# First trip of the GpSimd gather and scatter-add loops and of VectorE's dense loop written out ahead of the loop

A Trainium2 kernel in raw Bass, reviewed for correctness before it was run.

## The reference

~~~python
import numpy as np
import jax
import jax.numpy as jnp
def _softmax(x, axis=-1):
    return jax.nn.softmax(x, axis=axis)
def _gelu(x):
    return jax.nn.gelu(x, approximate=True)
def _silu(x):
    return jax.nn.silu(x)
def _sigmoid(x):
    return jax.nn.sigmoid(x)
def _layernorm(x, axis=-1, eps=1e-05):
    m = jnp.mean(x, axis=axis, keepdims=True)
    v = jnp.var(x, axis=axis, keepdims=True)
    return (x - m) / jnp.sqrt(v + eps)
def _scatter_add(tgt, idx, src, axis=0):
    return tgt.at[idx].add(src)
def _segment_sum(src, seg, n):
    return jax.ops.segment_sum(src, seg, n)
kernel_name = 'mk_gnn_preln_d2_gnn_r64_58d3a8'
def setup_inputs(seed: int=0):
    np.random.seed(seed)
    _w = jnp.asarray
    def _rec_inputs():
        import jax
        import jax.numpy as jnp
        _gk = jax.random.key(seed)
        x = -0.0005121 + 1.001 * jax.random.normal(jax.random.fold_in(_gk, 1), (100000, 32), jnp.float32)
        src = jax.random.randint(jax.random.fold_in(_gk, 2), (50000,), 0, 100000, jnp.int32)
        dst = jnp.minimum((100000 * jax.random.uniform(jax.random.fold_in(_gk, 3), (50000,)) ** 2.0).astype(jnp.int32), 99999)
        _o = jnp.argsort(dst, stable=True)
        src = src[_o]
        dst = dst[_o]
        edge_attr_3 = 0.000549083 + 1.00031 * jax.random.normal(jax.random.fold_in(_gk, 12), (50000, 3), jnp.float32)
        edge_attr_32 = -9.77346e-05 + 0.999888 * jax.random.normal(jax.random.fold_in(_gk, 13), (50000, 32), jnp.float32)
        edge_attr_5 = -0.000325185 + 1.00005 * jax.random.normal(jax.random.fold_in(_gk, 14), (50000, 5), jnp.float32)
        edge_weight1 = 0.000452788 + 0.999756 * jax.random.normal(jax.random.fold_in(_gk, 16), (50000, 1), jnp.float32)
        return (x, src, dst, edge_attr_3, edge_attr_32, edge_attr_5, edge_weight1)
    x, src, dst, edge_attr_3, edge_attr_32, edge_attr_5, edge_weight1 = _rec_inputs()
    def _L0_gnn_setup():
        import jax, jax.numpy as jnp
        import numpy as np
        import math
        M = 8
        COMBOS = [(0, 0, 0), (0, 1, 1), (1, 0, 1), (1, 1, 0), (1, 1, 1), (2, 1, 1)]
        def _cg_coeff(j1, m1, j2, m2, j3, m3):
            if m3 != m1 + m2:
                return 0.0
            f = math.factorial
            vmin = max(0, j2 - j3 - m1, j1 + m2 - j3)
            vmax = min(j1 + j2 - j3, j1 - m1, j2 + m2)
            pref = (2 * j3 + 1) * f(j3 + j1 - j2) * f(j3 - j1 + j2) * f(j1 + j2 - j3) / f(j1 + j2 + j3 + 1)
            pref *= f(j3 + m3) * f(j3 - m3) * f(j1 - m1) * f(j1 + m1) * f(j2 - m2) * f(j2 + m2)
            s = 0.0
            for v in range(vmin, vmax + 1):
                s += (-1) ** v / (f(v) * f(j1 + j2 - j3 - v) * f(j1 - m1 - v) * f(j2 + m2 - v) * f(j3 - j2 + m1 + v) * f(j3 - j1 - m2 + v))
            return math.sqrt(pref) * s
        def _su2_cg(l1, l2, l3):
            C = np.zeros((2 * l1 + 1, 2 * l2 + 1, 2 * l3 + 1), dtype=np.complex128)
            for m1 in range(-l1, l1 + 1):
                for m2 in range(-l2, l2 + 1):
                    m3 = m1 + m2
                    if -l3 <= m3 <= l3:
                        C[m1 + l1, m2 + l2, m3 + l3] = _cg_coeff(l1, m1, l2, m2, l3, m3)
            return C
        def _qmat(l):
            q = np.zeros((2 * l + 1, 2 * l + 1), dtype=np.complex128)
            for m in range(-l, 0):
                q[l + m, l + abs(m)] = 1 / np.sqrt(2)
                q[l + m, l - abs(m)] = -1j / np.sqrt(2)
            q[l, l] = 1.0
            for m in range(1, l + 1):
                q[l + m, l + abs(m)] = (-1) ** m / np.sqrt(2)
                q[l + m, l - abs(m)] = 1j * (-1) ** m / np.sqrt(2)
            return (-1j) ** l * q
        def _so3_cg(l1, l2, l3):
            C = np.einsum('ij,kl,mn,ikn->jlm', _qmat(l1), _qmat(l2), np.conj(_qmat(l3)).T, _su2_cg(l1, l2, l3))
            assert np.abs(C.imag).max() < 1e-06
            C = C.real
            return C / np.linalg.norm(C)
        CG = {c: jnp.asarray(_so3_cg(*c), dtype=jnp.float32) for c in COMBOS}
        N, E = (100000, 25000)
        ks = jax.random.split(jax.random.key(seed), 6)
        return {'node_irreps': jax.random.normal(ks[0], (N, 4 * M), jnp.float32), 'edge_index': jax.random.randint(ks[1], (2, E), 0, N, dtype=jnp.int32), 'sh0': jax.random.normal(ks[2], (E, 1), jnp.float32), 'sh1': jax.random.normal(ks[3], (E, 3), jnp.float32), 'sh2': jax.random.normal(ks[4], (E, 5), jnp.float32), 'W': jax.random.normal(ks[5], (len(COMBOS), M, M), jnp.float32)}
    _L0_gnn_all = _L0_gnn_setup()
    _L0_gnn_in = {k: v for k, v in _L0_gnn_all.items() if k in ('W',)}
    del _L0_gnn_all
    def _L1_gnn_setup():
        import jax, jax.numpy as jnp
        import numpy as np
        N_NODES = 50000
        N_EDGES = 25000
        D_FEAT = 32
        key = jax.random.key(seed)
        k1, k2, k3, k4 = jax.random.split(key, 4)
        node_feat = jax.random.normal(k1, (N_NODES, D_FEAT), dtype=jnp.float32)
        edge_feat = jax.random.normal(k2, (N_EDGES, D_FEAT), dtype=jnp.float32)
        eps = jnp.zeros((1,), dtype=jnp.float32)
        src = jax.random.randint(k3, (N_EDGES,), 0, N_NODES, dtype=jnp.int64)
        dst = jax.random.randint(k4, (N_EDGES,), 0, N_NODES, dtype=jnp.int64)
        return {'node_feat': node_feat, 'edge_feat': edge_feat, 'eps': eps, 'src': src, 'dst': dst}
    _L1_gnn_all = _L1_gnn_setup()
    _L1_gnn_in = {k: v for k, v in _L1_gnn_all.items() if k in ('eps',)}
    del _L1_gnn_all
    return {'x': x, 'src': src, 'dst': dst, 'edge_attr_3': edge_attr_3, 'edge_attr_32': edge_attr_32, 'edge_attr_5': edge_attr_5, 'edge_weight1': edge_weight1, 'L0_gnn_W': _L0_gnn_in['W'], 'L1_gnn_eps': _L1_gnn_in['eps']}
def reference(x, src, dst, edge_attr_3, edge_attr_32, edge_attr_5, edge_weight1, L0_gnn_W, L1_gnn_eps):
    import jax
    import jax.numpy as jnp
    def _L0_gnn_ref(node_irreps, edge_index, sh0, sh1, sh2, W):
        import jax, jax.numpy as jnp
        import numpy as np
        import math
        M = 8
        COMBOS = [(0, 0, 0), (0, 1, 1), (1, 0, 1), (1, 1, 0), (1, 1, 1), (2, 1, 1)]
        def _cg_coeff(j1, m1, j2, m2, j3, m3):
            if m3 != m1 + m2:
                return 0.0
            f = math.factorial
            vmin = max(0, j2 - j3 - m1, j1 + m2 - j3)
            vmax = min(j1 + j2 - j3, j1 - m1, j2 + m2)
            pref = (2 * j3 + 1) * f(j3 + j1 - j2) * f(j3 - j1 + j2) * f(j1 + j2 - j3) / f(j1 + j2 + j3 + 1)
            pref *= f(j3 + m3) * f(j3 - m3) * f(j1 - m1) * f(j1 + m1) * f(j2 - m2) * f(j2 + m2)
            s = 0.0
            for v in range(vmin, vmax + 1):
                s += (-1) ** v / (f(v) * f(j1 + j2 - j3 - v) * f(j1 - m1 - v) * f(j2 + m2 - v) * f(j3 - j2 + m1 + v) * f(j3 - j1 - m2 + v))
            return math.sqrt(pref) * s
        def _su2_cg(l1, l2, l3):
            C = np.zeros((2 * l1 + 1, 2 * l2 + 1, 2 * l3 + 1), dtype=np.complex128)
            for m1 in range(-l1, l1 + 1):
                for m2 in range(-l2, l2 + 1):
                    m3 = m1 + m2
                    if -l3 <= m3 <= l3:
                        C[m1 + l1, m2 + l2, m3 + l3] = _cg_coeff(l1, m1, l2, m2, l3, m3)
            return C
        def _qmat(l):
            q = np.zeros((2 * l + 1, 2 * l + 1), dtype=np.complex128)
            for m in range(-l, 0):
                q[l + m, l + abs(m)] = 1 / np.sqrt(2)
                q[l + m, l - abs(m)] = -1j / np.sqrt(2)
            q[l, l] = 1.0
            for m in range(1, l + 1):
                q[l + m, l + abs(m)] = (-1) ** m / np.sqrt(2)
                q[l + m, l - abs(m)] = 1j * (-1) ** m / np.sqrt(2)
            return (-1j) ** l * q
        def _so3_cg(l1, l2, l3):
            C = np.einsum('ij,kl,mn,ikn->jlm', _qmat(l1), _qmat(l2), np.conj(_qmat(l3)).T, _su2_cg(l1, l2, l3))
            assert np.abs(C.imag).max() < 1e-06
            C = C.real
            return C / np.linalg.norm(C)
        CG = {c: jnp.asarray(_so3_cg(*c), dtype=jnp.float32) for c in COMBOS}
        N, E = (node_irreps.shape[0], edge_index.shape[1])
        src = node_irreps[edge_index[0]]
        feats = {0: src[:, :M][:, :, None], 1: src[:, M:].reshape(E, M, 3)}
        sh = {0: sh0, 1: sh1, 2: sh2}
        msg = {0: jnp.zeros((E, M, 1), node_irreps.dtype), 1: jnp.zeros((E, M, 3), node_irreps.dtype)}
        for idx, (le, ln, lo) in enumerate(COMBOS):
            base = jnp.einsum('ijk,ei,emj->emk', CG[le, ln, lo], sh[le], feats[ln])
            msg[lo] = msg[lo] + jnp.einsum('io,eik->eok', W[idx], base)
        tgt = edge_index[1]
        agg0 = jax.ops.segment_sum(msg[0].reshape(E, M), tgt, num_segments=N)
        agg1 = jax.ops.segment_sum(msg[1].reshape(E, 3 * M), tgt, num_segments=N)
        return jnp.concatenate([agg0, agg1], axis=1)
    def _L1_gnn_ref(node_feat, edge_feat, eps, src, dst):
        import jax, jax.numpy as jnp
        import numpy as np
        N_NODES = 50000
        N_EDGES = 25000
        D_FEAT = 32
        m = jax.nn.relu(node_feat[src] + edge_feat)
        neigh = jax.ops.segment_sum(m, dst, num_segments=node_feat.shape[0])
        return (1.0 + eps[0]) * node_feat + neigh
    edge_index = jnp.stack([src, dst])
    h = jnp.maximum(_layernorm(x, axis=-1), 0.0)
    x = x + _L0_gnn_ref(h, edge_index, edge_weight1, edge_attr_3, edge_attr_5, L0_gnn_W)
    h = jnp.maximum(_layernorm(x, axis=-1), 0.0)
    x = x + _L1_gnn_ref(h, edge_attr_32, L1_gnn_eps, src, dst)
    return x
_drawn_inputs = setup_inputs
def setup_inputs(seed=0):
    import zlib
    import numpy as np
    out = dict(_drawn_inputs(seed))
    spreads = {}
    factors = {}
    for name, (base, spread) in spreads.items():
        noise = np.random.default_rng([zlib.crc32(name.encode()), seed]).standard_normal(out[name].shape)
        drawn = base * np.exp(spread * noise) if base else spread * noise
        out[name] = jnp.asarray(drawn.astype(out[name].dtype))
    for name, factor in factors.items():
        out[name] = (out[name] * factor).astype(out[name].dtype)
    return out
~~~

## The kernel before

This version passed the check below.

~~~python
import math
from contextlib import ExitStack
import numpy as np
import concourse.bass as bass
import concourse.mybir as mybir
P = 128
NODES, FEAT, EDGES = 100000, 32, 50000
MULT = 8
SPH = 9
EPS_LN = 1e-5
PAIRS_PER_CHUNK = 7
CHUNK = 2 * PAIRS_PER_CHUNK
CHUNKS_PER_BODY = 2
BODY = CHUNK * CHUNKS_PER_BODY
BODY_PAIRS = BODY // 2
BODIES = -(-EDGES // (P * BODY))
TILES = BODIES * BODY
PAIRS = TILES // 2
SPARE = NODES
PAD_DST = NODES + 2 * P
DENSE_ROWS = 56
DENSE_STEPS = 2 * -(-(PAD_DST + 1) // (2 * P * DENSE_ROWS))
ROWS_PER_PART = DENSE_STEPS * DENSE_ROWS
TABLE = P * ROWS_PER_PART
AHEAD = {1: 2, 2: 6}
COMBOS = [(0, 0, 0), (0, 1, 1), (1, 0, 1), (1, 1, 0), (1, 1, 1), (2, 1, 1)]
def clebsch_gordan():
    f = math.factorial
    def coefficient(j1, m1, j2, m2, j3, m3):
        if m3 != m1 + m2:
            return 0.0
        low = max(0, j2 - j3 - m1, j1 + m2 - j3)
        high = min(j1 + j2 - j3, j1 - m1, j2 + m2)
        pref = (2 * j3 + 1) * f(j3 + j1 - j2) * f(j3 - j1 + j2) * f(j1 + j2 - j3) / f(j1 + j2 + j3 + 1)
        pref *= f(j3 + m3) * f(j3 - m3) * f(j1 - m1) * f(j1 + m1) * f(j2 - m2) * f(j2 + m2)
        s = 0.0
        for v in range(low, high + 1):
            s += (-1) ** v / (f(v) * f(j1 + j2 - j3 - v) * f(j1 - m1 - v) * f(j2 + m2 - v)
                              * f(j3 - j2 + m1 + v) * f(j3 - j1 - m2 + v))
        return math.sqrt(pref) * s
    def su2(l1, l2, l3):
        c = np.zeros((2 * l1 + 1, 2 * l2 + 1, 2 * l3 + 1), dtype=np.complex128)
        for m1 in range(-l1, l1 + 1):
            for m2 in range(-l2, l2 + 1):
                if -l3 <= m1 + m2 <= l3:
                    c[m1 + l1, m2 + l2, m1 + m2 + l3] = coefficient(l1, m1, l2, m2, l3, m1 + m2)
        return c
    def real_basis(l):
        q = np.zeros((2 * l + 1, 2 * l + 1), dtype=np.complex128)
        for m in range(-l, 0):
            q[l + m, l + abs(m)] = 1 / np.sqrt(2)
            q[l + m, l - abs(m)] = -1j / np.sqrt(2)
        q[l, l] = 1.0
        for m in range(1, l + 1):
            q[l + m, l + abs(m)] = (-1) ** m / np.sqrt(2)
            q[l + m, l - abs(m)] = 1j * (-1) ** m / np.sqrt(2)
        return (-1j) ** l * q
    out = {}
    for l1, l2, l3 in COMBOS:
        c = np.einsum("ij,kl,mn,ikn->jlm", real_basis(l1), real_basis(l2),
                      np.conj(real_basis(l3)).T, su2(l1, l2, l3)).real
        out[l1, l2, l3] = (c / np.linalg.norm(c)).astype(np.float32)
    return out
def channel(f):
    return (0, f, 0) if f < MULT else (1, (f - MULT) // 3, (f - MULT) % 3)
def cg_table():
    cg = clebsch_gordan()
    sph = [(0, 0)] + [(1, i) for i in range(3)] + [(2, i) for i in range(5)]
    table = np.zeros((FEAT, FEAT, SPH), np.float32)
    for fi in range(FEAT):
        ln, _, j = channel(fi)
        for fo in range(FEAT):
            lo, _, k = channel(fo)
            for s, (le, i) in enumerate(sph):
                if (le, ln, lo) in cg:
                    table[fi, fo, s] = cg[le, ln, lo][i, j, k]
    return table.reshape(FEAT, FEAT * SPH)
W_BLOCKS = [(0, 3), (1, 1), (2, 4), (5, 5)]
def build(nc, x, src, dst, sh, edge_feat, cg, w_rows, eps, x1, out):
    fp32, i32 = mybir.dt.float32, mybir.dt.int32
    ALU, ACT, AX = mybir.AluOpType, mybir.ActivationFunctionType, mybir.AxisListType
    OUTS = FEAT * SPH
    ds = bass.ds
    with ExitStack() as ctx:
        def sb(name, shape, dt=fp32):
            return ctx.enter_context(nc.sbuf_tensor(name, shape, dt))
        def ps(name, shape):
            return ctx.enter_context(nc.psum_tensor(name, shape, fp32))
        def sem(name):
            return ctx.enter_context(nc.semaphore(name))
        sh_all = sb("sh_all", [P, TILES * SPH])
        edge_all = sb("edge_all", [P, TILES * FEAT])
        dst_int = sb("dst_int", [P, TILES], i32)
        dst_all = sb("dst_all", [P, TILES])
        off_spare = sb("off_spare", [P, TILES])
        row_all = sb("row_all", [P, TILES], i32)
        fetched = sb("fetched", [P, TILES * FEAT])
        ident = sb("ident", [P, P])
        earlier = sb("earlier", [P, 3 * P])
        spare_int = sb("spare_int", [P, 2], i32)
        spare = sb("spare", [P, 2])
        cg_sb = sb("cg_sb", [2 * FEAT, OUTS])
        w_sb = sb("w_sb", [2 * FEAT, len(W_BLOCKS) * MULT])
        mix = sb("mix", [2 * FEAT, OUTS])
        ln_eps = sb("ln_eps", [P, 1])
        gin_scale = sb("gin_scale", [P, 1])
        src_ring = sb("src_ring", [P, BODY], i32)
        gather_ring = sb("gather_ring", [P, BODY, FEAT])
        dst_ring = sb("dst_ring", [P, BODY])
        row_ring = sb("row_ring", [P, BODY], i32)
        sum_ring = sb("sum_ring", [P, BODY, FEAT])
        h_ring = sb("h_ring", [P, BODY, FEAT])
        hT = sb("hT", [2 * FEAT, 2, P])
        same = sb("same", [P, 2, 2, 2 * P])
        msg = sb("msg", [P, 2, 2, FEAT])
        prod = sb("prod", [P, 2, FEAT, SPH])
        junk = sb("junk", [P, 3 * P])
        earlier_n = sb("earlier_n", [P, 2])
        shift = sb("shift", [P, 2])
        ln_sum = sb("ln_sum", [P, CHUNK])
        centred = sb("centred", [P, CHUNK, FEAT])
        square = sb("square", [P, CHUNK, FEAT])
        ln_var = sb("ln_var", [P, CHUNK])
        ln_std = sb("ln_std", [P, CHUNK])
        ln_rstd = sb("ln_rstd", [P, CHUNK])
        normed = sb("normed", [P, CHUNK, FEAT])
        D = DENSE_ROWS
        dx = sb("dx", [P, 2, D, FEAT])
        d_out = sb("d_out", [P, 2, D, FEAT])
        d_cen = sb("d_cen", [P, D, FEAT])
        d_sq = sb("d_sq", [P, D, FEAT])
        d_h = sb("d_h", [P, D, FEAT])
        d_sum = sb("d_sum", [P, D])
        d_var = sb("d_var", [P, D])
        d_std = sb("d_std", [P, D])
        d_rstd = sb("d_rstd", [P, D])
        dstT = [ps(f"dstT{i}", [P, 512]) for i in range(2)]
        hT_ps = ps("hT_ps", [P, 512])
        y = [ps(f"y{i}", [P, 2, 512]) for i in range(2)]
        total = ps("total", [P, 512])
        edges_in = sem("edges_in")
        feat_in = sem("feat_in")
        x1_copied = sem("x1_copied")
        masks_ready = sem("masks_ready")
        consts_step = sem("consts_step")
        consts_ready = sem("consts_ready")
        dst_ready = sem("dst_ready")
        names = ["added", "dstT_ready", "hT_ready", "hT_copied", "y_ready", "y_used", "same_ready",
                 "earlier_ready", "shift_ready", "msg_ready", "total_ready", "total_copied",
                 "ring_dst_ready", "summed", "centred_ready", "square_ready", "var_ready", "std_ready",
                 "rstd_ready", "normed_ready", "chunk_ready", "unrelued", "src0", "src1",
                 "gathered0", "gathered1", "fetched0", "fetched1", "rows_ready", "gather_begun", "add_begun"]
        S = {layer: {n: sem(f"l{layer}_{n}") for n in names} for layer in (1, 2)}
        dn = {n: sem("dense_" + n) for n in ["in0", "in1", "summed", "centred", "square", "var", "std",
                                              "rstd", "h", "out", "stored0", "stored1"]}
        block = ctx.enter_context(nc.Block())
        def wait(eng, s, value):
            if isinstance(value, int) and value <= 0:
                return
            eng.wait_ge(s, value)
        def add_landed(i, pair):
            if isinstance(i, int) and i * BODY_PAIRS + pair < 0:
                return 0
            return i * BODY_PAIRS + pair + 2
        def bodies(eng, body):
            body(0)
            with eng.Fori(1, BODIES) as i:
                body(i)
        def cols(i, k, n, width=1):
            return ds(i * (BODY * width) + k * width, n * width)
        @block.sync
        def _(sp):
            def fetch(layer):
                s = S[layer]
                src_sem = [s["src0"], s["src1"]]
                fetched_sem = [s["fetched0"], s["fetched1"]]
                gathered = [s["gathered0"], s["gathered1"]]
                sp.dma_start(src_ring[:, 0:CHUNK], src[:, 0:CHUNK]).then_inc(src_sem[0], 16)
                with sp.Fori(0, BODIES) as i:
                    for h in range(2):
                        nxt = 1 - h
                        sp.wait_ge(s["gather_begun"], i * 2 + h + 1)
                        sp.dma_start(src_ring[:, nxt * CHUNK:(nxt + 1) * CHUNK],
                                     src[:, cols(i, (h + 1) * CHUNK, CHUNK)]).then_inc(src_sem[nxt], 16)
                        sp.wait_ge(gathered[h], i * (16 * CHUNK) + 16 * CHUNK)
                        sp.dma_start(fetched[:, cols(i, h * CHUNK, CHUNK, FEAT)],
                                     gather_ring[:, h * CHUNK:(h + 1) * CHUNK, :].rearrange("p t f -> p (t f)"))\
                            .then_inc(fetched_sem[h], 16)
                sp.wait_ge(src_sem[0], 16 * (BODIES + 1))
            sp.dma_start(dst_int[:, :], dst).then_inc(edges_in, 16)
            sp.dma_start(cg_sb[0:FEAT, :], cg).then_inc(edges_in, 16)
            sp.dma_start(cg_sb[FEAT:2 * FEAT, :], cg).then_inc(edges_in, 16)
            sp.dma_start(w_sb[:, :], w_rows).then_inc(edges_in, 16)
            sp.dma_start(gin_scale[:, :], eps.to_broadcast([P, 1])).then_inc(edges_in, 16)
            sp.dma_start(sh_all[:, :], sh).then_inc(edges_in, 16)
            sp.dma_start(x1.rearrange("(a b) f -> a (b f)", a=1024),
                         x.rearrange("(a b) f -> a (b f)", a=1024)).then_inc(x1_copied, 16)
            fetch(1)
            sp.dma_start(edge_all[:, :], edge_feat).then_inc(feat_in, 16)
            fetch(2)
        @block.gpsimd
        def _(pool):
            def gather(layer, table, i, h, k):
                s = S[layer]
                t = h * CHUNK + k
                if k == 0:
                    pool.wait_ge(s[f"src{h}"], i * 16 + 16)
                    pool.wait_ge(s[f"fetched{h}"], i * 16)
                    pool.sem_inc(s["gather_begun"], 1)
                pool.indirect_dma_start(gather_ring[:, t, :], None, table,
                                        bass.IndirectOffsetOnAxis(src_ring[:, t:t + 1], 0))\
                    .then_inc(s[f"gathered{h}"], 16)
            def add(layer, table, i, pair):
                s = S[layer]
                pool.wait_ge(s["total_copied"], i * BODY_PAIRS + pair + 1)
                pool.wait_ge(s["added"], i * (32 * BODY_PAIRS) + 32 * pair)
                pool.sem_inc(s["add_begun"], 1)
                for t in (2 * pair, 2 * pair + 1):
                    pool.indirect_dma_start(table, bass.IndirectOffsetOnAxis(row_ring[:, t:t + 1], 0),
                                            sum_ring[:, t, :], None, compute_op=ALU.add)\
                        .then_inc(s["added"], 16)
            def layer_dmas(layer, source, target, wait_for_target):
                ahead = AHEAD[layer]
                with pool.Fori(0, ahead) as i:
                    for t in range(BODY):
                        gather(layer, source, i, t // CHUNK, t % CHUNK)
                wait_for_target()
                with pool.Fori(ahead, BODIES) as i:
                    for pair in range(BODY_PAIRS):
                        for t in (2 * pair, 2 * pair + 1):
                            gather(layer, source, i, t // CHUNK, t % CHUNK)
                        add(layer, target, i - ahead, pair)
                with pool.Fori(BODIES - ahead, BODIES) as i:
                    for pair in range(BODY_PAIRS):
                        add(layer, target, i, pair)
                pool.wait_ge(S[layer]["added"], 32 * PAIRS)
            nc.gpsimd.memset(ident[:, :], 0.0).then_inc(masks_ready, 1)
            nc.gpsimd.memset(earlier[:, :], 1.0).then_inc(masks_ready, 1)
            nc.gpsimd.iota(spare_int[:, :], pattern=[[P, 2]], base=SPARE, channel_multiplier=1)\
                .then_inc(masks_ready, 1)
            pool.wait_ge(masks_ready, 3)
            nc.gpsimd.affine_select(out=ident[:, :], in_=ident[:, :], compare_op=ALU.not_equal, fill=1.0,
                                    base=0, pattern=[[-1, P]], channel_multiplier=1).then_inc(masks_ready, 1)
            for at in (0, 2 * P):
                nc.gpsimd.affine_select(out=earlier[:, at:at + P], in_=earlier[:, at:at + P],
                                        compare_op=ALU.is_gt, fill=0.0, base=0, pattern=[[-1, P]],
                                        channel_multiplier=1).then_inc(masks_ready, 1)
            layer_dmas(1, x, x1, lambda: pool.wait_ge(x1_copied, 16))
            pool.wait_ge(S[1]["fetched0"], 16 * BODIES)
            pool.wait_ge(S[1]["fetched1"], 16 * BODIES)
            def dense_stored():
                pool.wait_ge(dn["stored0"], 16 * (DENSE_STEPS // 2))
                pool.wait_ge(dn["stored1"], 16 * (DENSE_STEPS // 2))
            layer_dmas(2, x1, out, dense_stored)
        @block.scalar
        def _(act):
            def ring_dst(layer, i, h):
                s = S[layer]
                wait(act, s["dstT_ready"], i * BODY_PAIRS + (h - 1) * PAIRS_PER_CHUNK)
                nc.scalar.activation(dst_ring[:, h * CHUNK:(h + 1) * CHUNK],
                                     dst_all[:, cols(i, h * CHUNK, CHUNK)], ACT.Copy)\
                    .then_inc(s["ring_dst_ready"], 1)
            def norm_square(layer, i, h):
                s = S[layer]
                act.wait_ge(s["centred_ready"], i * 2 + h + 1)
                nc.scalar.activation(square[:, :, :], centred[:, :, :], ACT.Square).then_inc(s["square_ready"], 1)
            def norm_std(layer, i, h):
                s = S[layer]
                act.wait_ge(s["var_ready"], i * 2 + h + 1)
                nc.scalar.activation(ln_std[:, :], ln_var[:, :], ACT.Sqrt, bias=ln_eps[:, :],
                                     scale=1.0 / FEAT).then_inc(s["std_ready"], 1)
            def copy_total(layer, i, pair):
                s = S[layer]
                act.wait_ge(s["total_ready"], i * BODY_PAIRS + pair + 1)
                wait(act, s["add_begun"], add_landed(i, pair - BODY_PAIRS))
                nc.scalar.activation(sum_ring[:, 2 * pair:2 * pair + 2, :],
                                     total[:, 0:2 * FEAT].rearrange("p (a f) -> p a f", a=2),
                                     ACT.Copy).then_inc(s["total_copied"], 1)
            def copy_hT(i, pair):
                s = S[1]
                act.wait_ge(s["hT_ready"], i * BODY_PAIRS + pair + 1)
                wait(act, s["y_ready"], i * BODY_PAIRS + pair - 1)
                slot = pair % 2
                nc.scalar.activation(hT[:, slot, :], hT_ps[0:2 * FEAT, 0:P], ACT.Copy)\
                    .then_inc(s["hT_copied"], 1)
            act.wait_ge(consts_ready, 1)
            act.wait_ge(dst_ready, 1)
            def layer1(i):
                ring_dst(1, i, 0)
                norm_square(1, i, 0)
                norm_std(1, i, 0)
                for pair in range(BODY_PAIRS):
                    if pair == 3:
                        ring_dst(1, i, 1)
                        norm_square(1, i, 1)
                        norm_std(1, i, 1)
                    copy_hT(i, pair)
                    if pair:
                        copy_total(1, i, pair - 1)
                copy_total(1, i, BODY_PAIRS - 1)
            bodies(act, layer1)
            act.wait_ge(S[1]["added"], 32 * PAIRS)
            x1_rows = x1.rearrange("(p r) f -> p (r f)", p=P)
            out_rows = out.rearrange("(p r) f -> p (r f)", p=P)
            def dense_load(i, h):
                act.dma_start(dx[:, h, :, :].rearrange("p r f -> p (r f)"),
                              x1_rows[:, ds(i * (2 * D * FEAT) + h * D * FEAT, D * FEAT)])\
                    .then_inc(dn[f"in{h}"], 16)
            dense_load(0, 0)
            dense_load(0, 1)
            def dense(i, last=False):
                for h in range(2):
                    act.wait_ge(dn["centred"], i * 2 + h + 1)
                    nc.scalar.activation(d_sq[:, :, :], d_cen[:, :, :], ACT.Square).then_inc(dn["square"], 1)
                    act.wait_ge(dn["var"], i * 2 + h + 1)
                    nc.scalar.activation(d_std[:, :], d_var[:, :], ACT.Sqrt, bias=ln_eps[:, :],
                                         scale=1.0 / FEAT).then_inc(dn["std"], 1)
                    act.wait_ge(dn["out"], i * 2 + h + 1)
                    act.dma_start(out_rows[:, ds(i * (2 * D * FEAT) + h * D * FEAT, D * FEAT)],
                                  d_out[:, h, :, :].rearrange("p r f -> p (r f)")).then_inc(dn[f"stored{h}"], 16)
                    if not last:
                        dense_load(i + 1, h)
            with act.Fori(0, DENSE_STEPS // 2 - 1) as i:
                dense(i)
            dense(DENSE_STEPS // 2 - 1, last=True)
            act.wait_ge(S[1]["dstT_ready"], PAIRS)
            def relu_message(i, h):
                s = S[2]
                act.wait_ge(s["unrelued"], i * 2 + h + 1)
                wait(act, s["total_ready"], i * BODY_PAIRS + (h - 1) * PAIRS_PER_CHUNK)
                nc.scalar.activation(h_ring[:, h * CHUNK:(h + 1) * CHUNK, :], normed[:, :, :], ACT.Relu)\
                    .then_inc(s["chunk_ready"], 1)
            def layer2(i):
                for h in range(2):
                    ring_dst(2, i, h)
                    norm_square(2, i, h)
                    norm_std(2, i, h)
                    relu_message(i, h)
                    for pair in range(h * PAIRS_PER_CHUNK, (h + 1) * PAIRS_PER_CHUNK):
                        copy_total(2, i, pair)
            bodies(act, layer2)
        @block.vector
        def _(dve):
            bc = lambda ap, shape: ap.to_broadcast(shape)
            nc.vector.memset(ln_eps[:, :], EPS_LN).then_inc(consts_step, 1)
            dve.wait_ge(edges_in, 16 * 6)
            dve.wait_ge(masks_ready, 6)
            cg_v = cg_sb[:, :].rearrange("p (g s) -> p g s", s=SPH)
            mix_v = mix[:, :].rearrange("p (g s) -> p g s", s=SPH)
            w_v = w_sb[:, :].rearrange("p (b o) -> p b o", b=len(W_BLOCKS))
            nc.vector.tensor_tensor(mix_v[:, 0:MULT, :], cg_v[:, 0:MULT, :],
                                    w_v[:, 0, :].unsqueeze(2).to_broadcast([2 * FEAT, MULT, SPH]), ALU.mult)\
                .then_inc(consts_step, 1)
            for blk, s0, s1 in ((1, 0, 1), (2, 1, 4), (3, 4, 9)):
                for k in range(3):
                    nc.vector.tensor_tensor(
                        mix_v[:, MULT + k:FEAT:3, s0:s1], cg_v[:, MULT + k:FEAT:3, s0:s1],
                        w_v[:, blk, :].unsqueeze(2).to_broadcast([2 * FEAT, MULT, s1 - s0]), ALU.mult)\
                        .then_inc(consts_step, 1)
            nc.vector.tensor_copy(dst_all[:, :], dst_int[:, :]).then_inc(consts_step, 1)
            nc.vector.tensor_copy(spare[:, :], spare_int[:, :]).then_inc(consts_step, 1)
            nc.vector.tensor_scalar(gin_scale[:, :], gin_scale[:, :], 1.0, None, ALU.add).then_inc(consts_step, 1)
            dve.wait_ge(consts_step, 14)
            for b in range(2):
                last = nc.vector.tensor_scalar(off_spare[:, b:TILES:2], dst_all[:, b:TILES:2],
                                               spare[:, b:b + 1], None, ALU.subtract)
                last.then_inc(consts_step, 1)
            dve.wait_ge(consts_step, 16)
            dve.sem_inc(consts_ready, 1)
            dve.sem_inc(dst_ready, 1)
            def normalise(layer, i, h):
                s = S[layer]
                c1 = i * 2 + h + 1
                rows = fetched[:, cols(i, h * CHUNK, CHUNK, FEAT)].rearrange("p (t f) -> p t f", f=FEAT)
                wide = [P, CHUNK, FEAT]
                dve.wait_ge(s[f"fetched{h}"], i * 16 + 16)
                nc.vector.tensor_reduce(ln_sum[:, :], rows, axis=AX.X, op=ALU.add).then_inc(s["summed"], 1)
                dve.wait_ge(s["summed"], c1)
                nc.vector.scalar_tensor_tensor(out=centred[:, :, :], in0=ln_sum[:, :].unsqueeze(2).to_broadcast(wide),
                                               scalar=-1.0 / FEAT, in1=rows, op0=ALU.mult, op1=ALU.add)\
                    .then_inc(s["centred_ready"], 1)
                dve.wait_ge(s["square_ready"], c1)
                nc.vector.tensor_reduce(ln_var[:, :], square[:, :, :], axis=AX.X, op=ALU.add)\
                    .then_inc(s["var_ready"], 1)
                dve.wait_ge(s["std_ready"], c1)
                nc.vector.reciprocal(ln_rstd[:, :], ln_std[:, :]).then_inc(s["rstd_ready"], 1)
                dve.wait_ge(s["rstd_ready"], c1)
                if layer == 1:
                    wait(dve, s["hT_ready"], i * BODY_PAIRS + (h - 1) * PAIRS_PER_CHUNK)
                    to, done = h_ring[:, h * CHUNK:(h + 1) * CHUNK, :], s["chunk_ready"]
                else:
                    if not (isinstance(i, int) and i == 0 and h == 0):
                        dve.wait_ge(s["chunk_ready"], c1 - 1)
                    to, done = normed[:, :, :], s["normed_ready"]
                nc.vector.scalar_tensor_tensor(out=to, in0=centred[:, :, :], scalar=0.0,
                                               in1=ln_rstd[:, :].unsqueeze(2).to_broadcast(wide),
                                               op0=ALU.max, op1=ALU.mult).then_inc(done, 1)
                if layer == 2:
                    feats = edge_all[:, cols(i, h * CHUNK, CHUNK, FEAT)].rearrange("p (t f) -> p t f", f=FEAT)
                    dve.wait_ge(s["normed_ready"], c1)
                    nc.vector.tensor_tensor(normed[:, :, :], normed[:, :, :], feats, ALU.add)\
                        .then_inc(s["unrelued"], 1)
            def compare(layer, i, pair):
                s = S[layer]
                slot = pair % 2
                dve.wait_ge(s["dstT_ready"], i * BODY_PAIRS + pair + 1)
                wait(dve, s["total_ready"], i * BODY_PAIRS + pair - 1)
                for b in range(2):
                    last = nc.vector.tensor_scalar(same[:, slot, b, :], dstT[slot][:, 0:2 * P],
                                                   dst_all[:, cols(i, 2 * pair + b, 1)], None, ALU.is_equal)
                last.then_inc(s["same_ready"], 1)
            def count_earlier(i, pair):
                s = S[1]
                slot = pair % 2
                for b in range(2):
                    n = (b + 1) * P
                    last = nc.vector.scalar_tensor_tensor(
                        out=junk[:, b * P:b * P + n], in0=dstT[slot][:, 0:n], scalar=dst_all[:, cols(i, 2 * pair + b, 1)],
                        in1=earlier[:, b * P:b * P + n], op0=ALU.is_equal, op1=ALU.mult,
                        accum_out=earlier_n[:, b:b + 1])
                    last.then_inc(s["earlier_ready"], 1)
            def layer1(i):
                normalise(1, i, 0)
                s = S[1]
                for pair in range(BODY_PAIRS):
                    if pair == 3:
                        normalise(1, i, 1)
                    slot = pair % 2
                    q1 = i * BODY_PAIRS + pair + 1
                    t2 = cols(i, 2 * pair, 2)
                    dve.wait_ge(s["dstT_ready"], q1)
                    count_earlier(i, pair)
                    compare(1, i, pair)
                    dve.wait_ge(s["earlier_ready"], i * (2 * BODY_PAIRS) + 2 * pair + 2)
                    nc.vector.scalar_tensor_tensor(out=shift[:, :], in0=earlier_n[:, :], scalar=0.0,
                                                   in1=off_spare[:, t2], op0=ALU.is_gt, op1=ALU.mult)\
                        .then_inc(s["shift_ready"], 1)
                    dve.wait_ge(s["y_ready"], q1)
                    sph = sh_all[:, cols(i, 2 * pair, 2, SPH)].rearrange("p (t o s) -> p t o s", t=2, o=1)
                    nc.vector.tensor_tensor(prod[:, :, :, :],
                                            y[slot][:, :, 0:OUTS].rearrange("p t (g s) -> p t g s", s=SPH),
                                            sph.to_broadcast([P, 2, FEAT, SPH]), ALU.mult)\
                        .then_inc(s["y_used"], 1)
                    dve.wait_ge(s["shift_ready"], q1)
                    nc.vector.tensor_tensor(row_all[:, t2], dst_all[:, t2], shift[:, :], ALU.subtract)
                    wait(dve, s["add_begun"], add_landed(i, pair - BODY_PAIRS))
                    nc.vector.tensor_tensor(row_ring[:, 2 * pair:2 * pair + 2], dst_all[:, t2], shift[:, :],
                                            ALU.subtract).then_inc(s["rows_ready"], 1)
                    dve.wait_ge(s["y_used"], q1)
                    nc.vector.tensor_reduce(msg[:, slot, :, :], prod[:, :, :, :], axis=AX.X, op=ALU.add)\
                        .then_inc(s["msg_ready"], 1)
            bodies(dve, layer1)
            wide = [P, D, FEAT]
            def dense(i):
                for h in range(2):
                    k1 = i * 2 + h + 1
                    dve.wait_ge(dn[f"in{h}"], i * 16 + 16)
                    nc.vector.tensor_reduce(d_sum[:, :], dx[:, h, :, :], axis=AX.X, op=ALU.add)\
                        .then_inc(dn["summed"], 1)
                    dve.wait_ge(dn["summed"], k1)
                    nc.vector.scalar_tensor_tensor(out=d_cen[:, :, :], in0=d_sum[:, :].unsqueeze(2).to_broadcast(wide),
                                                   scalar=-1.0 / FEAT, in1=dx[:, h, :, :],
                                                   op0=ALU.mult, op1=ALU.add).then_inc(dn["centred"], 1)
                    dve.wait_ge(dn["square"], k1)
                    nc.vector.tensor_reduce(d_var[:, :], d_sq[:, :, :], axis=AX.X, op=ALU.add)\
                        .then_inc(dn["var"], 1)
                    dve.wait_ge(dn["std"], k1)
                    nc.vector.reciprocal(d_rstd[:, :], d_std[:, :]).then_inc(dn["rstd"], 1)
                    dve.wait_ge(dn["rstd"], k1)
                    nc.vector.scalar_tensor_tensor(out=d_h[:, :, :], in0=d_cen[:, :, :], scalar=0.0,
                                                   in1=d_rstd[:, :].unsqueeze(2).to_broadcast(wide),
                                                   op0=ALU.max, op1=ALU.mult).then_inc(dn["h"], 1)
                    dve.wait_ge(dn["h"], k1)
                    wait(dve, dn[f"stored{h}"], i * 16)
                    nc.vector.scalar_tensor_tensor(out=d_out[:, h, :, :], in0=d_h[:, :, :],
                                                   scalar=gin_scale[:, :], in1=dx[:, h, :, :],
                                                   op0=ALU.mult, op1=ALU.add).then_inc(dn["out"], 1)
            with dve.Fori(0, DENSE_STEPS // 2) as i:
                dense(i)
            dve.wait_ge(feat_in, 16)
            dve.wait_ge(S[1]["total_ready"], PAIRS)
            dve.wait_ge(S[1]["added"], 32 * PAIRS)
            def ring_rows(i, h):
                wait(dve, S[2]["add_begun"], add_landed(i, (h - 1) * PAIRS_PER_CHUNK - 1))
                nc.vector.tensor_copy(row_ring[:, h * CHUNK:(h + 1) * CHUNK], row_all[:, cols(i, h * CHUNK, CHUNK)])\
                    .then_inc(S[2]["rows_ready"], 1)
            def layer2(i):
                for h in range(2):
                    normalise(2, i, h)
                    ring_rows(i, h)
                    for pair in range(h * PAIRS_PER_CHUNK, (h + 1) * PAIRS_PER_CHUNK):
                        compare(2, i, pair)
            bodies(dve, layer2)
        @block.tensor
        def _(pe):
            def spread_dst(layer, i, pair):
                s = S[layer]
                slot = pair % 2
                if pair % PAIRS_PER_CHUNK == 0:
                    pe.wait_ge(s["ring_dst_ready"], i * 2 + pair // PAIRS_PER_CHUNK + 1)
                wait(pe, s["same_ready"], i * BODY_PAIRS + pair - 1)
                for b in range(2):
                    t = 2 * pair + b
                    last = nc.tensor.matmul(dstT[slot][:, b * P:(b + 1) * P],
                                            dst_ring[:, t:t + 1].to_broadcast([P, P]), ident[:, :],
                                            start=True, stop=True)
                last.then_inc(s["dstT_ready"], 1)
            def expand(i, pair):
                s = S[1]
                slot = pair % 2
                nc.tensor.transpose(hT_ps[0:2 * FEAT, 0:P],
                                    h_ring[:, 2 * pair:2 * pair + 2, :].rearrange("p t f -> p (t f)"),
                                    ident[:, :]).then_inc(s["hT_ready"], 1)
                pe.wait_ge(s["hT_copied"], i * BODY_PAIRS + pair + 1)
                wait(pe, s["y_used"], i * BODY_PAIRS + pair - 1)
                for b in range(2):
                    rows = slice(b * FEAT, (b + 1) * FEAT)
                    last = nc.tensor.matmul(y[slot][:, b, 0:OUTS], hT[rows, slot, :], mix[rows, :],
                                            start=True, stop=True)
                last.then_inc(s["y_ready"], 1)
            def combine(layer, i, pair):
                s = S[layer]
                slot = pair % 2
                pe.wait_ge(s["same_ready"], i * BODY_PAIRS + pair + 1)
                if layer == 1:
                    pe.wait_ge(s["msg_ready"], i * BODY_PAIRS + pair + 1)
                wait(pe, s["total_copied"], i * BODY_PAIRS + pair)
                for a in range(2):
                    to = total[:, a * FEAT:(a + 1) * FEAT]
                    for b in range(2):
                        m = msg[:, slot, b, :] if layer == 1 else h_ring[:, 2 * pair + b, :]
                        last = nc.tensor.matmul(to, same[:, slot, b, a * P:(a + 1) * P], m,
                                                start=(b == 0), stop=(b == 1))
                last.then_inc(s["total_ready"], 1)
            pe.wait_ge(consts_ready, 1)
            def layer1(i):
                for pair in range(BODY_PAIRS):
                    if pair % PAIRS_PER_CHUNK == 0:
                        pe.wait_ge(S[1]["chunk_ready"], i * 2 + pair // PAIRS_PER_CHUNK + 1)
                    wait(pe, S[1]["hT_copied"], i * BODY_PAIRS + pair)
                    spread_dst(1, i, pair)
                    expand(i, pair)
                    if pair:
                        combine(1, i, pair - 1)
                combine(1, i, BODY_PAIRS - 1)
            bodies(pe, layer1)
            pe.wait_ge(S[1]["total_copied"], PAIRS)
            pe.wait_ge(S[1]["same_ready"], PAIRS)
            def layer2(i):
                for h in range(2):
                    for pair in range(h * PAIRS_PER_CHUNK, (h + 1) * PAIRS_PER_CHUNK):
                        spread_dst(2, i, pair)
                        if pair % PAIRS_PER_CHUNK == 0:
                            pe.wait_ge(S[2]["chunk_ready"], i * 2 + h + 1)
                        else:
                            combine(2, i, pair - 1)
                    combine(2, i, (h + 1) * PAIRS_PER_CHUNK - 1)
            bodies(pe, layer2)
def kernel(x, src, dst, edge_attr_3, edge_attr_32, edge_attr_5, edge_weight1, L0_gnn_W, L1_gnn_eps):
    import concourse.bacc as bacc
    from concourse.bass_utils import run_bass_kernel_spmd
    def padded(a, rows, fill=0):
        a = np.asarray(a)
        out = np.full((rows,) + a.shape[1:], fill, a.dtype)
        out[:len(a)] = a
        return out
    slots = P * TILES
    src_cols = np.zeros((P, TILES + CHUNK), np.int32)
    src_cols[:, :TILES] = padded(src, slots).reshape(P, TILES)
    sh = np.concatenate([np.asarray(edge_weight1), np.asarray(edge_attr_3), np.asarray(edge_attr_5)], axis=1)
    w = np.asarray(L0_gnn_W)
    w_rows = np.stack([np.stack([w[W_BLOCKS[b][channel(f)[0]], channel(f)[1]] for b in range(len(W_BLOCKS))])
                       for f in range(FEAT)]).reshape(FEAT, -1)
    arrays = {
        "x": padded(x, TABLE),
        "src": src_cols,
        "dst": padded(dst, slots, PAD_DST).reshape(P, TILES),
        "sh": padded(sh, slots).reshape(P, TILES * SPH),
        "edge_feat": padded(edge_attr_32, slots).reshape(P, TILES * FEAT),
        "cg": cg_table(),
        "w_rows": np.concatenate([w_rows, w_rows]),
        "eps": np.asarray(L1_gnn_eps).reshape(1, 1),
    }
    nc = bacc.Bacc("TRN2", target_bir_lowering=False, num_devices=1)
    feeds, args = {}, []
    for name, a in arrays.items():
        feeds[f"in_{name}"] = np.ascontiguousarray(a)
        args.append(nc.dram_tensor(f"in_{name}", a.shape, mybir.dt.from_np(a.dtype), kind="ExternalInput").ap())
    x1 = nc.dram_tensor("x1", (TABLE, FEAT), mybir.dt.float32, kind="Internal").ap()
    out = nc.dram_tensor("out", (TABLE, FEAT), mybir.dt.float32, kind="ExternalOutput").ap()
    build(nc, *args, x1, out)
    result = run_bass_kernel_spmd(nc, [feeds], core_ids=[0])
    return result.results[0]["out"][:NODES]
~~~

## The change

The helper `bodies`, which emits trip 0 with a plain Python index and the rest as a hardware loop, gains a trip count and now also serves the GpSimd DMA loops and VectorE's dense loop. With a constant index on trip 0, `wait` can leave out the waits for zero on `fetched`, `added` and `stored`. The steady loop in `layer_dmas` is renumbered so that its index counts scatter-add bodies and the gathers run `ahead` bodies in front.

~~~diff
--- before.py
+++ after.py
@@ -161,11 +161,11 @@
         def add_landed(i, pair):
             if isinstance(i, int) and i * BODY_PAIRS + pair < 0:
                 return 0
             return i * BODY_PAIRS + pair + 2
-        def bodies(eng, body):
+        def bodies(eng, body, n=BODIES):
             body(0)
-            with eng.Fori(1, BODIES) as i:
+            with eng.Fori(1, n) as i:
                 body(i)
         def cols(i, k, n, width=1):
             return ds(i * (BODY * width) + k * width, n * width)
         @block.sync
@@ -204,33 +204,35 @@
                 s = S[layer]
                 t = h * CHUNK + k
                 if k == 0:
                     pool.wait_ge(s[f"src{h}"], i * 16 + 16)
-                    pool.wait_ge(s[f"fetched{h}"], i * 16)
+                    wait(pool, s[f"fetched{h}"], i * 16)
                     pool.sem_inc(s["gather_begun"], 1)
                 pool.indirect_dma_start(gather_ring[:, t, :], None, table,
                                         bass.IndirectOffsetOnAxis(src_ring[:, t:t + 1], 0))\
                     .then_inc(s[f"gathered{h}"], 16)
             def add(layer, table, i, pair):
                 s = S[layer]
                 pool.wait_ge(s["total_copied"], i * BODY_PAIRS + pair + 1)
-                pool.wait_ge(s["added"], i * (32 * BODY_PAIRS) + 32 * pair)
+                wait(pool, s["added"], i * (32 * BODY_PAIRS) + 32 * pair)
                 pool.sem_inc(s["add_begun"], 1)
                 for t in (2 * pair, 2 * pair + 1):
                     pool.indirect_dma_start(table, bass.IndirectOffsetOnAxis(row_ring[:, t:t + 1], 0),
                                             sum_ring[:, t, :], None, compute_op=ALU.add)\
                         .then_inc(s["added"], 16)
             def layer_dmas(layer, source, target, wait_for_target):
                 ahead = AHEAD[layer]
-                with pool.Fori(0, ahead) as i:
+                def gather_body(i):
                     for t in range(BODY):
                         gather(layer, source, i, t // CHUNK, t % CHUNK)
-                wait_for_target()
-                with pool.Fori(ahead, BODIES) as i:
+                def add_body(i):
                     for pair in range(BODY_PAIRS):
                         for t in (2 * pair, 2 * pair + 1):
-                            gather(layer, source, i, t // CHUNK, t % CHUNK)
-                        add(layer, target, i - ahead, pair)
+                            gather(layer, source, i + ahead, t // CHUNK, t % CHUNK)
+                        add(layer, target, i, pair)
+                bodies(pool, gather_body, ahead)
+                wait_for_target()
+                bodies(pool, add_body, BODIES - ahead)
                 with pool.Fori(BODIES - ahead, BODIES) as i:
                     for pair in range(BODY_PAIRS):
                         add(layer, target, i, pair)
                 pool.wait_ge(S[layer]["added"], 32 * PAIRS)
@@ -474,10 +476,9 @@
                     wait(dve, dn[f"stored{h}"], i * 16)
                     nc.vector.scalar_tensor_tensor(out=d_out[:, h, :, :], in0=d_h[:, :, :],
                                                    scalar=gin_scale[:, :], in1=dx[:, h, :, :],
                                                    op0=ALU.mult, op1=ALU.add).then_inc(dn["out"], 1)
-            with dve.Fori(0, DENSE_STEPS // 2) as i:
-                dense(i)
+            bodies(dve, dense, DENSE_STEPS // 2)
             dve.wait_ge(feat_in, 16)
             dve.wait_ge(S[1]["total_ready"], PAIRS)
             dve.wait_ge(S[1]["added"], 32 * PAIRS)
             def ring_rows(i, h):
~~~

## The check

The check is the build for the chip, then a run in the instruction-level simulator with its race detector on. The run must end, and the outputs must be finite and agree with the reference within bounds. The ways it can end:

A. it passes
B. a data race: two accesses to the same memory (SBUF, PSUM or DRAM) that nothing orders, a PSUM bank conflict among them
C. a semaphore race: a wait that different increments can meet, or an increment or clear that is not ordered with a wait and can change what the wait sees
D. deadlock or hang: instructions wait on each other for ever, whether the build finds the cycle, the simulator stops, or the run times out
E. NaN or inf turns up in an output or on the way
F. wrong values: finite, but they differ from the reference by more than the check allows
G. a read of memory that was never written or still holds another tile's data, or an access out of bounds
H. the build refuses the kernel: no space, an operand or instruction that the hardware rules do not allow, or a check of the builder such as low-precision accumulation
I. the chip stops the program with an error

## The review, before the run

**Constants.** `BODIES` = ceil(50000 / 3584) = 14, `BODY_PAIRS` = 14, `PAIRS` = 196, `AHEAD` = 2 and 6. `DENSE_STEPS` = 2·ceil(100257 / 14336) = 14, so the dense loop has 7 trips.

**Trip coverage.**
- Layer 1 gathers: `bodies(pool, gather_body, 2)` emits bodies 0 and 1. `add_body` runs i = 0..11 and gathers `i + ahead` = 2..13.
- Layer 1 adds: 0..11 in `add_body`, then 12 and 13 in the closing loop.
- Layer 2 gathers: 0..5, then 6..13. Its adds are 0..7, then 8..13.
- Each gather and each add is issued once, in the old order. `wait_for_target()` still stands between the leading gathers and the first add.
- Dense: `dense(0)`, then `Fori(1, 7)`. ScalarE's side, six trips plus a last one, still matches.

**Waits that disappear.** `wait` drops only Python integers `<= 0`.
- In `gather`, `i * 16` is 0 only for body 0 of each layer. Peeled `add_body(0)` passes `0 + ahead`, so it still waits for `fetched` >= 32 in layer 1 and 96 in layer 2.
- In `add`, `32 * pair` is dropped only for body 0, pair 0. Pairs 1..13 keep 32..416.
- Semaphores start at zero and each layer has its own, so a wait for zero ordered nothing.

**gather_ring and src_ring.**
- Body 0 of layer 1 overwrites nothing.
- Body 0 of layer 2 reuses `gather_ring` after `pool.wait_ge(S[1]["fetched0"], 16 * BODIES)` and its twin.
- SP refills the other half of `src_ring` only after `gather_begun`. It has by then waited for `gathered` on the previous chunk, so no gather still reads that half. The increments remain 28 per layer.

**Gather completion counts.** `gathered{h}` rises by 16·14 = 224 per chunk, and SP waits for `i * 224 + 224`. The next gathers on that half wait for `fetched{h}`, so the next batch cannot help meet this wait. The Trainium skill's DMA page says only the full increment shows landed data; every wait here is for a full batch.

**Scatter-adds.**
- The two DMAs of a pair share `added`, and the next pair waits for both. The chain is complete from pair 1 on.
- The first add of layer 1 follows `x1_copied`. The first of layer 2 follows `dense_stored`, which waits for 16·7 on both halves.
- `add_begun` is raised after the wait on `added`, so `add_landed` (q + 2) still means that pair q has landed before `sum_ring` or `row_ring` is reused.
- `row_ring` reaches GpSimd through the same chain as before: `msg_ready` or `same_ready`, then `total_ready`, then `total_copied`.

**Dense on VectorE.** With i = 0 the waits are `in{h}` >= 16 and k1 = 1 and 2; the skipped one is `stored{h}` >= 0. `d_out` half h is rewritten from trip 1 on after `stored{h}` >= 16·i. The peeled trip touches only `d_*`, `dx` and `gin_scale`, so its new place straight after the layer 1 loop exposes no shared buffer.

**Deadlock.** No wait was added or raised. GpSimd's instruction order is unchanged, so no new cycle can form.

**Build.** `(i + ahead) * 16 + 16` has the same form as the former `(i - ahead) * BODY_PAIRS + pair + 1`. No sliced operand in `gather` or `add` depends on `i`. GpSimd's static indirect DMAs per layer grow from 112 to 196, while the number executed does not change.

**Numerics, PSUM, SBUF.** No arithmetic, shape, bank or allocation changed.

**Least trusted place.** `bodies(pool, gather_body, ahead)` in layer 1 becomes `Fori(1, 2)`, a loop of one trip, a form not used before. Either loop form, testing at the top or at the bottom, runs it once, with i = 1 and waits of 32 on `src` and 16 on `fetched`.

Chances: A 0.89, B 0.03, C 0.02, D 0.02, E 0.005, F 0.01, G 0.005, H 0.015, I 0.005.

Forecast: A

## The result

The version passed the check.

## Which parts matter

Each of these was run through the same check:

- the change without its part at lines 208 to 208 (from `pool.wait_ge(s[f"fetched{h}"], i * 16)`) of the kernel before: passed the check
- the change without its part at lines 216 to 216 (from `pool.wait_ge(s["added"], i * (32 * BODY_PAIRS) + 32 * pair)`) of the kernel before: passed the check
- the change without its part at lines 224 to 232 (from `with pool.Fori(0, ahead) as i:`) of the kernel before: passed the check

## Why

The change keeps the work of every engine in its old order and writes some first trips out ahead of their loops. `BODIES` is 14, `BODY_PAIRS` 14, `ahead` 2 and 6, and the dense loop has 7 trips.

**Trip numbers.** The old steady loop counted gather bodies and added `i - ahead`. The new one counts add bodies and gathers `i + ahead`.
- Layer 1 gathers bodies 0–1, then 2–13, and adds 0–11, then 12–13.
- Layer 2 gathers 0–5, then 6–13, and adds 0–7, then 8–13.

Had `bodies(pool, add_body, BODIES - ahead)` kept the default `n=BODIES`, layer 1 would reach gather body 14. Its second half would wait for `src1` >= 240. SP raises `src1` once per body, to 224 at most, so that wait could never be met (not run).

Had `+ ahead` been left out, the peeled trip would gather with the waits of body 0 again. Its `src` wait would already be met and its `fetched` wait dropped, so it would overwrite `gather_ring` with nothing ordering it behind SP's copy to `fetched` (not run).

**Dropped waits.** `if isinstance(value, int) and value <= 0: return` can act only on a Python number.
- In `gather` the value is zero for body 0 alone. The peeled `add_body(0)` passes `0 + ahead`, so it still waits for 32 or 96 on `fetched`.
- In `add` only body 0, pair 0 loses its wait. Pair 1 still waits for 32, so each pair's two scatter-adds finish before the next pair's start.
- Each layer has its own semaphores, which start at zero, so the dropped waits ordered nothing.

**First use of each buffer.** Layer 2's first gathers reuse `gather_ring` after `pool.wait_ge(S[1]["fetched0"], 16 * BODIES)` and the same wait on `fetched1`. The first scatter-add of each layer stands after `wait_for_target()`: `x1_copied` in layer 1, both `stored` counts in layer 2. In layer 2, moving that call below `bodies(pool, add_body, BODIES - ahead)` would let scatter-adds run beside the last dense stores into their target (not run).

**Dense loop.** The peeled trip still waits for `in0` and `in1`. ScalarE issues those loads only after `act.wait_ge(S[1]["added"], 32 * PAIRS)`, so `x1` is complete when read. The one wait dropped is `stored{h}` for zero, before anything has been stored from `d_out`. Trip i from 1 on waits for 16·i.

**What the runs decide.** Three parts were left out one at a time, and every version passed.
- With the plain `wait_ge` back in `gather`, or back in `add`, the peeled trip waits for a constant zero. That is accepted, so neither replacement is needed for the pass.
- With the old GpSimd loops back, the index is a loop value and `wait` emits every wait. That passes too.

So the old and new loop forms are both sound under this check, and the pass hangs on none of these three parts.

**What stays open.** No run leaves out `bodies(dve, dense, DENSE_STEPS // 2)` alone. That part rests on the kernel before, which looped over all 7 trips and passed, and on this version. The runs report only pass or fail, so whether the peeling saves time is not shown.

## On a chip

No run on a chip is shown. The Trainium skill's DMA page (DMA: Bandwidth & Descriptors) says that another DMA's write to the same bytes is lost if it lands between an accumulating DMA's read and its write, and that a destination row repeated within one scatter keeps only one addend; the code meets this with the per-pair wait on `added` and with `row_ring` sending repeated rows to spare rows, none of which the change altered in effect. Whether those guards hold under real DMA timing rests on the page and the code, not on a measurement of this kernel.

## The review in hindsight

The forecast was right. The deciding step was to follow the value passed to `wait` and not just the name of the trip: "Peeled `add_body(0)` passes `0 + ahead`, so it still waits for `fetched` >= 32 in layer 1 and 96 in layer 2." With the list of gather and add bodies per layer, this closed the two failures of the renumbering named under Why.

"a wait for zero ordered nothing" was the review's ground for the dropped waits, and the runs that put the plain `wait_ge` back in `gather` and in `add` agree with it. The run with the old GpSimd loops passed too; that the order of work is the same follows from the code.

The place it trusted least, the one-trip `Fori(1, 2)`, was a fair choice: the kernel before had no loop of one trip, and the pass settles it for this check.

One small flaw is in the dense paragraph. It speaks of the peeled trip's "new place straight after the layer 1 loop", but the first trip already ran there; only its form changed. The stronger argument was the `in{h}` wait, which the review quotes without tracing it back to `added`.

## What to carry to other kernels

When a loop's first trip is written out with a constant index, list the trips every engine runs before and after, and evaluate each wait at that index, offsets such as `i + ahead` included. A dropped wait for zero ordered nothing by itself; look for an earlier user of the buffer, such as a previous layer sharing the ring, and find the wait that covers it. When an index is renumbered, check the trip count against the producer's total increments, because one trip too many can wait for a count that never comes.
